# Zero-filling of the expert output buffer with a smaller tile and a later schedule, plus re-timed output-weight set loads and routing steps

A Trainium2 kernel in Tile, reviewed for correctness before it was run.

## The reference

~~~python
import numpy as np
import jax
import jax.numpy as jnp
def _softmax(x, axis=-1):
    return jax.nn.softmax(x, axis=axis)
def _gelu(x):
    return jax.nn.gelu(x, approximate=True)
def _silu(x):
    return jax.nn.silu(x)
def _sigmoid(x):
    return jax.nn.sigmoid(x)
def _layernorm(x, axis=-1, eps=1e-05):
    m = jnp.mean(x, axis=axis, keepdims=True)
    v = jnp.var(x, axis=axis, keepdims=True)
    return (x - m) / jnp.sqrt(v + eps)
def _scatter_add(tgt, idx, src, axis=0):
    return tgt.at[idx].add(src)
def _segment_sum(src, seg, n):
    return jax.ops.segment_sum(src, seg, n)
kernel_name = 'mk_sandwich_d1_jaxref_r8_52352d'
def setup_inputs(seed: int=0):
    np.random.seed(seed)
    _w = jnp.asarray
    def _L0_attn_setup():
        import jax, jax.numpy as jnp
        import numpy as np
        import math
        B, T, E = (2, 256, 256)
        G, QPG, D = (4, 4, 128)
        def sinusoidal_pe(t, d, dtype):
            pos = jnp.arange(t, dtype=jnp.float32)[:, None]
            i = jnp.arange(0, d, 2, dtype=jnp.float32)
            inv_freq = jnp.exp(-(jnp.log(10000.0) * i / d))
            ang = pos * inv_freq
            pe = jnp.zeros((t, d), dtype=jnp.float32)
            pe = pe.at[:, 0::2].set(jnp.sin(ang)).at[:, 1::2].set(jnp.cos(ang))
            return pe.astype(dtype)
        key = jax.random.key(seed)
        ks = jax.random.split(key, 6)
        s = lambda fan_in: 1.0 / math.sqrt(fan_in)
        return {'x': jax.random.normal(ks[0], (B, T, E), dtype=jnp.float32), 'wq': jax.random.uniform(ks[1], (E, G * QPG * D), jnp.float32, -s(E), s(E)), 'bq': jax.random.uniform(ks[2], (G * QPG * D,), jnp.float32, -s(E), s(E)), 'wkv': jax.random.uniform(ks[3], (E, 2 * G * D), jnp.float32, -s(E), s(E)), 'bkv': jax.random.uniform(ks[4], (2 * G * D,), jnp.float32, -s(E), s(E)), 'wo': jax.random.uniform(ks[5], (G * QPG * D, E), jnp.float32, -s(G * QPG * D), s(G * QPG * D))}
    _L0_attn_in = _L0_attn_setup()
    def _L0_ffn_setup():
        import jax, jax.numpy as jnp
        import numpy as np
        H = 256
        F = 176
        E = 64
        TOP_K = 6
        CAP = 64
        SCALE = 1.0
        F_SH = 2 * F
        B, S = (1, 256)
        key = jax.random.key(seed)
        ks = jax.random.split(key, 8)
        s = 0.02
        return {'hidden_states': jax.random.normal(ks[0], (B, S, H), jnp.float32), 'gate_w': jax.random.normal(ks[1], (E, H), jnp.float32) * s, 'w_gate': jax.random.normal(ks[2], (E, H, F), jnp.float32) * s, 'w_up': jax.random.normal(ks[3], (E, H, F), jnp.float32) * s, 'w_down': jax.random.normal(ks[4], (E, F, H), jnp.float32) * s, 'sh_gate': jax.random.normal(ks[5], (F_SH, H), jnp.float32) * s, 'sh_up': jax.random.normal(ks[6], (F_SH, H), jnp.float32) * s, 'sh_down': jax.random.normal(ks[7], (H, F_SH), jnp.float32) * s}
    _L0_ffn_in = _L0_ffn_setup()
    _d = {'L0_attn_x': _L0_attn_in['x'], 'L0_attn_wq': _L0_attn_in['wq'], 'L0_attn_bq': _L0_attn_in['bq'], 'L0_attn_wkv': _L0_attn_in['wkv'], 'L0_attn_bkv': _L0_attn_in['bkv'], 'L0_attn_wo': _L0_attn_in['wo'], 'L0_ffn_gate_w': _L0_ffn_in['gate_w'], 'L0_ffn_w_gate': _L0_ffn_in['w_gate'], 'L0_ffn_w_up': _L0_ffn_in['w_up'], 'L0_ffn_w_down': _L0_ffn_in['w_down'], 'L0_ffn_sh_gate': _L0_ffn_in['sh_gate'], 'L0_ffn_sh_up': _L0_ffn_in['sh_up'], 'L0_ffn_sh_down': _L0_ffn_in['sh_down']}
    _x0 = _d['L0_attn_x']
    _d['L0_attn_x'] = jax.random.normal(jax.random.fold_in(jax.random.key(seed), 1), (8, 512, 256), dtype=_x0.dtype)
    del _x0
    return _d
def reference(L0_attn_x, L0_attn_wq, L0_attn_bq, L0_attn_wkv, L0_attn_bkv, L0_attn_wo, L0_ffn_gate_w, L0_ffn_w_gate, L0_ffn_w_up, L0_ffn_w_down, L0_ffn_sh_gate, L0_ffn_sh_up, L0_ffn_sh_down):
    def _L0_attn_ref(x, wq, bq, wkv, bkv, wo):
        import jax, jax.numpy as jnp
        import numpy as np
        import math
        B, T, E = (2, 256, 256)
        G, QPG, D = (4, 4, 128)
        def sinusoidal_pe(t, d, dtype):
            pos = jnp.arange(t, dtype=jnp.float32)[:, None]
            i = jnp.arange(0, d, 2, dtype=jnp.float32)
            inv_freq = jnp.exp(-(jnp.log(10000.0) * i / d))
            ang = pos * inv_freq
            pe = jnp.zeros((t, d), dtype=jnp.float32)
            pe = pe.at[:, 0::2].set(jnp.sin(ang)).at[:, 1::2].set(jnp.cos(ang))
            return pe.astype(dtype)
        b, t, e = x.shape
        q = (x @ wq + bq).reshape(b, t, G, QPG, D).transpose(0, 2, 3, 1, 4)
        kv = (x @ wkv + bkv).reshape(b, t, G, 1, 2 * D).transpose(0, 2, 3, 1, 4)
        k, v = (kv[..., :D], kv[..., D:])
        pe = sinusoidal_pe(t, D, x.dtype)
        q = q + pe
        k = k + pe
        scores = jnp.einsum('bgqtd,bgksd->bgqts', q, k) / math.sqrt(D)
        causal = jnp.tril(jnp.ones((t, t), dtype=bool))
        scores = jnp.where(causal, scores, -jnp.inf)
        probs = jax.nn.softmax(scores, axis=-1)
        out = jnp.einsum('bgqts,bgksd->btgqd', probs, v).reshape(b, t, G * QPG * D)
        return out @ wo
    def _L0_ffn_ref(hidden_states, gate_w, w_gate, w_up, w_down, sh_gate, sh_up, sh_down):
        import jax, jax.numpy as jnp
        import numpy as np
        H = 256
        F = 176
        E = 64
        TOP_K = 6
        CAP = 64
        SCALE = 1.0
        F_SH = 2 * F
        B, S = (1, 256)
        b, s, _ = hidden_states.shape
        x = hidden_states.reshape(-1, H)
        T = x.shape[0]
        logits = x.astype(jnp.float32) @ gate_w.astype(jnp.float32).T
        scores = jax.nn.softmax(logits, axis=-1)
        topk_w, topk_idx = jax.lax.top_k(scores, TOP_K)
        topk_w = topk_w * SCALE
        eid = topk_idx.reshape(-1)
        x_exp = jnp.repeat(x, TOP_K, axis=0)
        order = jnp.argsort(eid)
        eid_s = eid[order]
        counts = jnp.bincount(eid, length=E)
        starts = jnp.cumsum(counts) - counts
        pos = jnp.arange(T * TOP_K) - starts[eid_s]
        valid = pos < CAP
        pos_c = jnp.where(valid, pos, CAP)
        buf = jnp.zeros((E, CAP + 1, H), x.dtype).at[eid_s, pos_c].set(x_exp[order])
        g = jax.nn.silu(jnp.einsum('ech,ehf->ecf', buf, w_gate))
        u = jnp.einsum('ech,ehf->ecf', buf, w_up)
        d = jnp.einsum('ecf,efh->ech', g * u, w_down)
        out_s = jnp.where(valid[:, None], d[eid_s, pos_c], 0.0)
        out_exp = jnp.zeros_like(out_s).at[order].set(out_s)
        y = jnp.einsum('tkh,tk->th', out_exp.reshape(T, TOP_K, H), topk_w)
        y = y.astype(x.dtype).reshape(b, s, H)
        gs = jax.nn.silu(hidden_states @ sh_gate.T)
        us = hidden_states @ sh_up.T
        y = y + gs * us @ sh_down.T
        return y
    x = L0_attn_x
    x = x + _layernorm(_L0_attn_ref(_layernorm(x, axis=-1), L0_attn_wq, L0_attn_bq, L0_attn_wkv, L0_attn_bkv, L0_attn_wo), axis=-1)
    x = x + _layernorm(_L0_ffn_ref(_layernorm(x, axis=-1), L0_ffn_gate_w, L0_ffn_w_gate, L0_ffn_w_up, L0_ffn_w_down, L0_ffn_sh_gate, L0_ffn_sh_up, L0_ffn_sh_down), axis=-1)
    return x
_drawn_inputs = setup_inputs
def setup_inputs(seed=0):
    import zlib
    import numpy as np
    out = dict(_drawn_inputs(seed))
    spreads = {}
    factors = {'L0_attn_bq': 2.822,
     'L0_ffn_gate_w': 3.506,
     'L0_ffn_w_gate': 2.861,
     'L0_ffn_w_up': 2.748,
     'L0_ffn_w_down': 2.758}
    for name, (base, spread) in spreads.items():
        noise = np.random.default_rng([zlib.crc32(name.encode()), seed]).standard_normal(out[name].shape)
        drawn = base * np.exp(spread * noise) if base else spread * noise
        out[name] = jnp.asarray(drawn.astype(out[name].dtype))
    for name, factor in factors.items():
        out[name] = (out[name] * factor).astype(out[name].dtype)
    return out
~~~

## The kernel before

This version passed the check below.

Parts that the change does not touch are left out, as marked.

~~~python
import itertools
import math
from contextlib import ExitStack
import concourse.bass as bass
import concourse.tile as tile
from concourse import mybir
from concourse._compat import with_exitstack
from concourse.bass import ds, ts
from concourse.masks import make_identity
F32 = mybir.dt.float32
U32 = mybir.dt.uint32
I32 = mybir.dt.int32
BF16 = mybir.dt.bfloat16
AF = mybir.ActivationFunctionType
ALU = mybir.AluOpType
AX = mybir.AxisListType
P = 128
B, T, E = 8, 512, 256
NT = B * T
NI = T // P
BS = 32
HALF = P // 2
NB = 5
NC = E // P
G, QPG, D = 4, 4, 128
NH = G * QPG
NX, F, TOPK, CAP = 64, 176, 6, 64
FC = F // 2
NM = NX // 2
FSH = 2 * F
SH_CHUNKS = [(0, 128), (128, 128), (256, 96)]
EPS = 1e-5
NEG = -3.0e38
BIG = 3.0e38
ROW = E + NX
WARM = 14
EARLY = 5
ET_ROWS = EARLY * T
LROW = ROW + NX
TH = T // 2
JOINED_FROM, JOINED_TO = 2, (EARLY + 1) * G
CROSSED = range(1, B - 1)
@with_exitstack
def sandwich_kernel(ctx, tc, x, wq, bq_t, wkv, bk_t, bv, wo, gate_wt, w_gate, w_up, w_down,
                    sh_gate_t, sh_up_t, sh_down_t, pe_t, out):
    nc = tc.nc
    PSUM = bass.MemoryType.PSUM
    const = ctx.enter_context(tc.tile_pool(name="const", bufs=1))
    dram = ctx.enter_context(tc.tile_pool(name="dram", bufs=1, space=bass.MemoryType.DRAM))
    small = ctx.enter_context(tc.tile_pool(name="small", bufs=4))
    ps_s = ctx.enter_context(tc.tile_pool(name="ps_s", bufs=3, space=PSUM))
    ps_m = ctx.enter_context(tc.tile_pool(name="ps_m", bufs=3, space=PSUM))
    ps_o = ctx.enter_context(tc.tile_pool(name="ps_o", bufs=1, space=PSUM))
    ex_d = [dram.tile([P, QPG, NB * HALF], F32, tag=f"ex{n}_d", name=f"ex{n}_d") for n in range(2)]
    exr_d = [dram.tile([P, NI, NC * NI * BS], F32, tag=f"exr{n}_d", name=f"exr{n}_d") for n in range(2)]
    x1_d = dram.tile([NT, E], F32, tag="x1_d", name="x1_d")
    xg_d = dram.tile([ET_ROWS + 1, ROW], F32, tag="xg_d", name="xg_d")
    y_d = dram.tile([2 * (ET_ROWS + CAP), E], F32, tag="y_d", name="y_d")
    lxg_d = dram.tile([NT - ET_ROWS, LROW], F32, tag="lxg_d", name="lxg_d")
    ly_d = dram.tile([NT - ET_ROWS, E], F32, tag="ly_d", name="ly_d")
    ws_d = [dram.tile([P, 3, 2, P], F32, tag=f"ws{g}_d", name=f"ws{g}_d") for g in range(G)]
    wc_d = [dram.tile([P, 4, 2, P], F32, tag=f"wc{g}_d", name=f"wc{g}_d") for g in range(G)]
    def bank(shape, name):
        return ps_m.tile(shape, F32, tag="m", name=name)
    ident = const.tile([P, P], F32, tag="ident", name="ident")
    make_identity(nc, ident)
    mhalf = const.tile([P, NI], F32, tag="mhalf", name="mhalf")
    nc.gpsimd.memset(mhalf, -0.5)
    mhalf_abs = const.tile([P, NI], F32, tag="mhalf_abs", name="mhalf_abs")
    nc.gpsimd.memset(mhalf_abs, 0.5)
    def norm_scales(tiles, name, order=range(NI)):
        n = len(tiles)
        st = small.tile([P, n, 6], F32, tag="st", name=f"st_{name}")
# ... lines 74 to 76 left out
    def scales_of(st, n, name):
        mv = small.tile([P, n, 2], F32, tag="mv", name=f"mv_{name}")
        for i in range(n):
            nc.vector.bn_aggr(mv[:, i, :], st[:, i, :])
        ve = small.tile([P, n], F32, tag="ve", name=f"ve_{name}")
        nc.vector.tensor_scalar_add(ve, mv[:, :, 1], EPS)
        rs = small.tile([P, n], F32, tag="rs", name=f"rs_{name}")
        nc.gpsimd.tensor_tensor(rs, ve, mhalf[:, :n], ALU.pow)
        return mv, rs
    def shifts(mv, rs, name):
        shift = small.tile([P, NI], F32, tag="shift", name=f"shift_{name}")
# ... lines 88 to 101 left out
    def transpose_rows(dst, rows, name):
        for c in range(NC):
            pt = ps_s.tile([P, T], F32, tag="s", name=f"pt_{name}_{c}")
# ... lines 105 to 117 left out
    def in_order(xt, c):
        return xt[:, c, :] if len(xt.shape) == 3 else xt[:, :, c, :, :].rearrange("p a i t -> p i a t")
    def as_taken(out, xt):
        return out if len(xt.shape) == 3 else out.rearrange("p (i a t) -> p i a t", i=NI, a=NI)
    with ExitStack() as part:
        def pool(name, bufs):
            return part.enter_context(tc.tile_pool(name=name, bufs=bufs))
        wpool = pool("weights", 1)
        p1 = pool("p1", 1)
        p2 = pool("p2", 2)
        p3 = pool("p3", 2)
        ET = mybir.EngineType
        order = ExitStack()
        order.enter_context(tc.manual_schedule(engines={ET.PE, ET.DVE, ET.Activation, ET.Pool, ET.SP}))
        def load(ap, shape, name):
            t = wpool.tile(shape, F32, tag=name, name=name)
            nc.sync.dma_start(out=t, in_=ap)
            return t
        def load_x(b):
            t = p2.tile([P, NI, E], F32, tag="x", name=f"x_{b}")
# ... lines 138 to 145 left out
        warm = ps_s.tile([P, T], F32, tag="s", name="warm")
        for n in range(WARM):
            nc.tensor.matmul(warm[:, :P], lhsT=ident, rhs=ident, start=True, stop=True)
        wkv_sb = wpool.tile([P, NC, G, 2, D], F32, tag="wkv_sb", name="wkv_sb")
        for c in range(NC):
            (nc.sync, nc.scalar)[c].dma_start(out=wkv_sb[:, c], in_=wkv[ts(c, P), :].rearrange("p (g k d) -> p g k d", g=G, k=2))
        wq_first = wpool.tile([P, NC, QPG * D], F32, tag="wq_sb0", name="wq_sb0")
        nc.scalar.dma_start(out=wq_first, in_=wq[:, : QPG * D].rearrange("(c p) n -> p c n", p=P))
        bk_sb = load(bk_t, [D, G], "bk_sb")
        bq_sb = load(bq_t, [D, NH], "bq_sb")
        pe_sb = load(pe_t, [D, T], "pe_sb")
        bv_sb = load(bv.rearrange("(g d) -> d g", d=D), [D, G], "bv_sb")
# ... lines 158 to 160 left out
        def load_whole(n):
            t = whole[n] = wpool.tile([D, QPG, E], F32, tag="wc", name=f"wo_{n}")
            nc.sync.dma_start(out=t, in_=wo.rearrange("(h d) e -> d h e", d=D)[:, ts(n % G, QPG), :])
        load_whole(0)
        partial = wpool.tile([P, 2, 7, P], F32, tag="partial", name="partial")
        sg_sb, su_sb = [wpool.tile([P, NC, FSH + NX // 2], F32, tag=name, name=name) for name in ("sg_sb", "su_sb")]
# ... lines 167 to 170 left out
        sd_sb = wpool.tile([P, len(SH_CHUNKS), E], F32, tag="sd_sb", name="sd_sb")
        for n, (f0, fw) in enumerate(SH_CHUNKS):
            nc.sync.dma_start(out=sd_sb[:fw, n, :], in_=sh_down_t[ds(f0, fw), :])
        mask = wpool.tile([P, T], F32, tag="mask", name="mask")
# ... lines 175 to 179 left out
        weighed = [wpool.tile([P, NB + 1, NI, 2, BS], F32, tag=f"e{at}", name=f"e{at}") for at in range(2)]
        identb = wpool.tile([P, P], BF16, tag="identb", name="identb")
        nc.vector.tensor_copy(identb, ident)
        sorting = p3.tile([P, 2 * (CAP + T // 2) + T // 2], F32, tag="wgu_late", name="sorting", bufs=1)
        keyrow = sorting[:, 2 * (CAP + T // 2) :]
        offs = wpool.tile([P, 1], F32, tag="offs", name="offs")
        own = wpool.tile([P, 1], F32, tag="own", name="own")
        ones = wpool.tile([P, P], BF16, tag="ones", name="ones")
        upto = wpool.tile([P, P], BF16, tag="upto", name="upto")
        places = wpool.tile([P, CAP], F32, tag="places", name="places")
        turn = wpool.tile([1, NM], F32, tag="turn", name="turn")
        def constants():
# ... lines 192 to 194 left out
            for odd in range(2):
                nc.gpsimd.memset(offs[ts(odd, CAP), :], float(NT + odd * (ET_ROWS + CAP)))
                nc.gpsimd.iota(own[ts(odd, CAP), :], pattern=[[0, 1]], base=0, channel_multiplier=1,
                               allow_small_or_imprecise_dtypes=True)
# ... lines 199 to 204 left out
            nc.gpsimd.iota(turn, pattern=[[-1, NM]], base=NM, channel_multiplier=0,
                           allow_small_or_imprecise_dtypes=True)
            for e in weighed:
                nc.gpsimd.memset(e, 0.0)
        def zeros():
            zero = p1.tile([P, ROW], F32, tag="hid", name="zero")
            nc.gpsimd.memset(zero, 0.0)
            nc.sync.dma_start(out=xg_d[ET_ROWS : ET_ROWS + 1, :], in_=zero[0:1, :])
            nc.sync.dma_start(out=y_d[ET_ROWS : ET_ROWS + CAP, :], in_=zero[:CAP, :E])
            yield
            for r in range(ET_ROWS + CAP, 2 * (ET_ROWS + CAP), P):
                n = min(P, 2 * (ET_ROWS + CAP) - r)
                nc.sync.dma_start(out=y_d[r : r + n, :], in_=zero[:n, :E])
                yield
        NK = B * NH
        seqs = {}
        live = {}
        po = {}
        def prepare(b):
            s = seqs[b] = {"kt": {}, "v": {}}
            def rows():
                s["x"] = load_x(b) if b else x_first
            def scales():
                s["scales"] = norm_scales(tiles_of(s["x"]), f"a{b}")
            def normal():
                mv, rs = s.pop("scales")
                s["xn"] = p1.tile([P, NI, E], F32, tag="xn", name=f"xn_{b}")
                for i in range(NI):
                    normalize(s["xn"][:, i, :], s["x"][:, i, :], mv, rs, i)
            def turn():
                if 0 < b <= EARLY + 1:
                    blocks = p1.tile([P, NI, NC, NI, BS], F32, tag="y", name=f"xb_a{b}")
                    def rows():
                        s["rows"] = p1.tile([P, NI, NC, NI, BS], F32, tag="y", name=f"xr_a{b}")
# ... lines 239 to 241 left out
                s["xnt"] = p2.tile([P, NC, T], F32, tag="xnt", name=f"xnt_{b}")
                transpose_rows(s["xnt"], s["xn"], f"a{b}")
            def sort():
                s["xnt"] = p2.tile([P, NC, T], F32, tag="xnt", name=f"xnt_{b}")
# ... lines 246 to 253 left out
        def keys(b, g):
# ... lines 255 to 258 left out
            kt = s["kt"][g] = p2.tile([D, T], F32, tag="kt", name=f"kt_{b}_{g}")
            nc.vector.scalar_tensor_tensor(kt, pk, bk_sb[:, g : g + 1], pe_sb, ALU.add, ALU.add)
        def values(b, g, n):
            s = seqs[b]
            if n == 0:
                s["v"][g] = p2.tile([P, NI, D], F32, tag="v", name=f"v_{b}_{g}")
# ... lines 265 to 270 left out
        def group_step(k):
            b, n = divmod(k, NH)
            g, step = n // QPG + 1, n % QPG
            b, g = (b, g) if g < G else (b + 1, 0)
# ... lines 275 to 280 left out
        def units_of(k):
            b, n = divmod(k, NH)
            g, m = divmod(n, NI)
            return b, g, m, ((NI * 2 - 1 - m, NB + 1), (m, 2))
# ... lines 285 to 287 left out
        def queries(k):
# ... lines 289 to 292 left out
            if not pair:
                halves[half] = p2.tile([D, 2 * NI, QPG, BS], F32, tag="qt", name=f"qt_{half}")
# ... lines 295 to 307 left out
        def join_heads(g):
            t = p3.tile([P, 4, 2, D], F32, tag="wgu" if g >= 2 else "wd", name=f"heads_{g}")
# ... lines 310 to 318 left out
        def join_rows(b):
            (x11, x12), (x21, x22) = [sides_of(seqs[b]["xnt"], c) for c in range(NC)]
            if "rows" not in joined:
                joined["rows"] = p3.tile([P, 4, 2, P], F32, tag="wd_late", name="rows_joined", bufs=1)
# ... lines 323 to 332 left out
        def ask(k):
            group, pair = k // QPG + 1, k % QPG // 2
            b, g = divmod(group, G)
            if pair == 0:
                for half in (2 * group, 2 * group + 1):
                    halves[half] = p2.tile([D, 2 * NI, QPG, BS], F32, tag="qt" if group % 2 else "rows",
# ... lines 339 to 353 left out
            l["r"] = r = [p3.tile([D, 2, P], F32, tag=tag, name=f"{tag}_{k}") for tag in ("gxt", "ht")]
# ... lines 355 to 371 left out
        def ask_rest(k):
            l = asked[k]
            third = ps_s.tile([P, 2, P], F32, tag="s", name=f"third_{k}")
# ... lines 375 to 383 left out
        def rows_at(k):
            flat = p2.tile([P, NB * 2 * P], F32, tag="rows", name=f"by_rows_{k}")
# ... lines 386 to 401 left out
        def scores(k, q):
            b, g, m, _ = units_of(k)
            if k not in live:
                live[k] = {"least": small.tile([P, NI], F32, tag="least", name=f"least_{k}"),
                           "total": small.tile([P, NI], F32, tag="total", name=f"total_{k}")}
            l, row = live[k], rows_of_scores(k, q)[2]
            w = (row + 1) * BS
            at = row - NI if m >= 2 else row % (2 * NI)
            psc = ps_s.tile([P, T], F32, tag="s", name=f"psc_{k}_{q}")
            nc.tensor.matmul(psc[:, :w], lhsT=halves[k // 2][:, at, :, :].rearrange("d h t -> d (h t)"),
                             rhs=seqs[b]["kt"][g][:, :w], start=True, stop=True)
            e = blocks_of(k, q)
            nc.vector.tensor_tensor_reduce(
                out=e, in0=psc[:, :w].rearrange("p (c t) -> p c t", t=BS),
                in1=mask[:, T - w :].rearrange("p (c t) -> p c t", t=BS), scale=-1.0 / math.sqrt(D), scalar=BIG,
                op0=ALU.add, op1=ALU.min, accum_out=l["least"][:, q : q + 1])
            nc.scalar.activation(e, e, AF.Exp, bias=l["least"][:, q : q + 1], scale=-1.0,
                                 accum_out=l["total"][:, q : q + 1])
        def weigh(k):
            l = live[k]
            recip = small.tile([P, NI], F32, tag="recip", name=f"recip_{k}")
# ... lines 423 to 433 left out
        def turned(k):
            eb = p2.tile([P, NI, NB, 2, BS], F32, tag="eb", name=f"eb_{k}")
# ... lines 436 to 439 left out
            for h in range(QPG):
                nc.sync.dma_start(out=ex[:, h, :].rearrange("(a s) f -> s a f", s=BS),
                                  in_=eb[ts(h, BS)].rearrange("s a j r t -> s a (j r t)"))
            while readings:
                readings.pop()()
            l = live[k]
            l["et"] = p2.tile([P, QPG, NB, HALF], F32, tag="et", name=f"et_{k}")
            nc.sync.dma_start(out=l["et"].rearrange("s h j f -> s (h j f)"), in_=ex.rearrange("p h f -> p (h f)"))
            while next_rows:
                next_rows.pop()()
        def turned_at_once(k, evictions=(on_act, on_dve) * 2):
            l = live[k]
            et = l["et"] = p2.tile([P, QPG, NB, HALF], F32, tag="et", name=f"et_{k}")
# ... lines 453 to 455 left out
            for n in range(0, len(terms), NI):
                some = terms[n : n + NI]
                pt = ps_s.tile([P, NI, QPG, BS], F32, tag="s", name=f"pe_{k}_{n}")
                for at, e in enumerate(some):
                    nc.tensor.transpose(pt[:, at, :, :].rearrange("p h t -> p (h t)"), e, ident)
                evictions[n // NI](rows[:, n : n + len(some), :, :], pt[:, : len(some), :, :])
        def mix(k):
# ... lines 463 to 471 left out
            if k % 2 == 0:
                tag = "ac" if b == B - 1 and k % 4 else "ao"
                results[k // 2] = p2.tile([D, 2, QPG, P], F32, tag=tag, name=f"ao_{k}", bufs=1)
# ... lines 475 to 484 left out
        def project(j, i):
            b, n = divmod(j, 2 * G)
            if n == 0 and i == 0:
                po[b] = [ps_o.tile([P, 2, E], F32, tag=f"o{n}", name=f"po_{b}_{n}") for n in range(2)]
# ... lines 489 to 493 left out
        def blocks_of_whole(t):
            return t.rearrange("d (n k) (u e) -> d k u n e", k=2, u=2)
        def make_sets(g):
            w = blocks_of_whole(whole[g])
            t = p1.tile([P, 4, 2, P], F32, tag="xt2", name=f"sets_{g}")
            for k in range(2):
                nc.scalar.dma_start(out=ws_d[g][:, k], in_=w[:, k, 0])
            nc.scalar.dma_start(out=wc_d[g][:, 0], in_=w[:, 1, 1])
            nc.gpsimd.tensor_sub(t[:, 0], w[:, 0, 1], w[:, 0, 0])
            nc.gpsimd.tensor_sub(t[:, 1], w[:, 1, 1], t[:, 0])
            yield
            nc.gpsimd.tensor_sub(t[:, 2], w[:, 1, 1], w[:, 0, 1])
            nc.gpsimd.tensor_sub(t[:, 3], w[:, 1, 0], t[:, 1])
            yield
            nc.scalar.dma_start(out=wc_d[g][:, 1:], in_=t[:, :3])
            nc.scalar.dma_start(out=ws_d[g][:, 2], in_=t[:, 3])
            yield
        def load_set(n, which):
            d, count = (ws_d, wc_d)[which][n % G], (3, 4)[which]
            if n % 2 and n < (EARLY + 1) * G - 1:
                homes = [((p3, "gx"), (p3, "gx"), (p3, "gx")), ((p3, "dd"), (p3, "dd"), (p3, "dd"), (p2, "gt"))][which]
                tiles = []
                for k, (q, tag) in enumerate(homes):
                    t = q.tile([P, 2, P], F32, tag=tag, name=f"set{which}_{n}_{k}", bufs=3 if q is p3 else 1)
                    nc.sync.dma_start(out=t.rearrange("p n e -> p (n e)"), in_=d[:, k].rearrange("p n e -> p (n e)"))
                    tiles.append(t)
            else:
                t = wpool.tile([P, count, 2, P], F32, tag=("ws", "wc")[which], name=f"set{which}_{n}")
# ... lines 522 to 528 left out
        def cross(j):
            x11, x12, x21, x22 = sides_of_results(j)
            t = crossed[j] = p2.tile([D, 4, 2, P], F32, tag="ac", name=f"crossed_{j}", bufs=1)
# ... lines 532 to 535 left out
        def multiply(j, factors, name, tag):
            bank_ = ps_o.tile([P, len(factors[0]), P], F32, tag=tag, name=f"{name}_{j}")
# ... lines 538 to 557 left out
        def combine(b, odd):
            t = partial[:, odd]
            if not odd:
                outs[b] = p1.tile([P, NI, E], F32, tag="xn", name=f"o_{b}")
# ... lines 562 to 565 left out
            nc.gpsimd.tensor_add(t[:, 3], t[:, 4], t[:, 3])
            nc.gpsimd.tensor_add(second, t[:, 2:5:2], t[:, 6:7].to_broadcast([P, 2, P]))
            nc.gpsimd.tensor_add(first[:, 1], t[:, 5], t[:, 3])
        def projected(k):
# ... lines 570 to 573 left out
        def projections(k):
            j, odd, b, n, last = projected(k)
            if j < 0:
                return
            if b not in CROSSED:
                for i in () if odd else tiles_at(j):
                    project(j, i)
            elif not odd:
                straight(j)
            elif not last:
                across(j)
        def projections_before(k):
            j, odd, b, n, last = projected(k)
            if b in CROSSED and not odd:
                cross(j)
        def projections_behind(k):
            j, odd, b, n, last = projected(k)
            if b in CROSSED:
                if not odd:
                    add_up(j, 0)
                elif not last:
                    add_up(j, 1)
                if last and not odd:
                    across(j)
        def projections_end(k):
            j, odd, b, n, last = projected(k)
            if b in CROSSED:
                if last and not odd:
                    add_up(j, 1)
                if n == 2 * G - 2 and odd:
# ... lines 604 to 614 left out
        def route(b, xg, l):
# ... lines 616 to 619 left out
            most = small.tile([P, NI], F32, tag="most", name=f"most_{b}")
            nc.vector.tensor_reduce(most, pg, AX.X, ALU.max, negate=True)
            sc = p1.tile([P, NI, NX], F32, tag="sc", name=f"sc_{b}")
            total = small.tile([P, NI], F32, tag="gtotal", name=f"gtotal_{b}")
# ... lines 624 to 627 left out
            recip = small.tile([P, NI], F32, tag="grecip", name=f"grecip_{b}")
            nc.vector.reciprocal(recip, total)
            top = small.tile([P, NI, 8], F32, tag="top", name=f"top_{b}")
            left = p1.tile([P, NI, NX], F32, tag="sc", name=f"left_{b}")
# ... lines 632 to 640 left out
            chosen = p1.tile([P, NI, NX], BF16, tag="chosen", name=f"chosen_{b}")
            nc.vector.tensor_scalar(chosen, left, 0.0, None, ALU.is_lt)
            if b >= EARLY:
# ... lines 644 to 651 left out
                at = table["places"] = p1.tile([P, NI, NX], F32, tag="sc", name=f"places_{b}")
                nc.vector.tensor_add(at, pp[:, :NI, :], base.unsqueeze(1).to_broadcast([P, NI, NX]))
                nc.vector.tensor_mul(at, at, chosen)
                if b + 1 < B:
                    table["base"] = p1.tile([P, NX], F32, tag="base", name=f"base_{b + 1}", bufs=2)
                    nc.vector.tensor_add(table["base"], base, pp[:, NI, :])
                nc.sync.dma_start(out=rows_of(lxg_d, b * T - ET_ROWS)[:, :, :ROW], in_=xg)
                nc.sync.dma_start(out=rows_of(lxg_d, b * T - ET_ROWS)[:, :, ROW:], in_=at)
                yield
                return
# ... lines 662 to 676 left out
        def tables():
            room = p2.tile([P, T], F32, tag="gt", name="tables", bufs=1)
# ... lines 679 to 695 left out
            row = room[:, 5 * CAP + NM : 6 * CAP]
            nc.vector.tensor_scalar(row, pk, 0.0, float(ET_ROWS - NT), ALU.is_equal, ALU.mult)
            nc.vector.tensor_sub(row, row, pk)
            idx = p1.tile([P, NM, 2], U32, tag="idx", name="idx")
# ... lines 700 to 702 left out
        def free_slots():
            first, both = table["first"], table["room"][:NX, : 2 * CAP]
            nc.vector.tensor_scalar(both[:, :CAP], first, 0.0, None, ALU.is_gt)
            taken = p1.tile([NX, 1], F32, tag="taken", name="taken_sum")
# ... lines 707 to 710 left out
            room = p1.tile([NX, 1], F32, tag="room", name="room")
# ... lines 712 to 716 left out
            table["base"] = p1.tile([P, NX], F32, tag="base", name=f"base_{EARLY}", bufs=2)
# ... lines 718 to 731 left out
            work = table["work"] = p1.tile([1, 1 + NM], I32, tag="work", name="work")
# ... lines 733 to 736 left out
        def start_pair(m):
            l = pairs[m] = {"m": m}
            l["gx"] = p3.tile([P, ROW], F32, tag="gx", name=f"gx_{m}", bufs=3)
# ... lines 740 to 742 left out
        def load_gate_up(key):
            l, queue = pairs[key], nc.sync if key == "late" else nc.scalar
            m = l["m"]
            l["wgu"] = p3.tile([P, 2, 2, 2, F], F32, name=f"wgu_{key}", **l.get("wgu_at", {"tag": "wgu"}))
# ... lines 747 to 749 left out
        def load_down(key):
            l, queue = pairs[key], nc.sync if key == "late" else nc.scalar
            m = l["m"]
            l["wd"] = p3.tile([FC, 2, 2, E], F32, name=f"wd_{key}", **l.get("wd_at", {"tag": "wd"}))
            queue.dma_start(out=l["wd"].rearrange("p e c h -> p e (c h)"),
                            in_=w_down[ds(m * 2, 2)].rearrange("e (p c) h -> p e (c h)", p=FC))
        def turn_rows(key):
            l = pairs[key]
            pt = ps_s.tile([P, 2, P], F32, tag="s", name=f"ptx_{key}")
# ... lines 759 to 761 left out
            l["gxt"] = p3.tile([P, 2, P], F32, tag="gxt", name=f"gxt_{key}")
            on_dve(l["gxt"], pt)
            l["gw"] = p3.tile([P, 2], F32, tag="gw", name=f"gw_{key}", bufs=4)
            nc.vector.tensor_copy(l["gw"], l["gx"][:, E + 2 * key : E + 2 * key + 2])
        def gate_up(key):
# ... lines 767 to 772 left out
            l["hid"] = p3.tile([P, F], F32, tag="xhid", name=f"hid_{key}")
# ... lines 774 to 780 left out
        def turn_hidden(key):
            l = pairs[key]
            pt = ps_s.tile([P, 2, P], F32, tag="s", name=f"pth_{key}")
# ... lines 784 to 786 left out
            l["ht"] = p3.tile([FC, 2, P], F32, tag="ht", name=f"ht_{key}")
            on_dve(l["ht"], pt[:FC])
        def down(key):
# ... lines 790 to 795 left out
            dd = l["dd"] = p3.tile([P, E], F32, tag="dd", name=f"dd_{key}", bufs=3)
# ... lines 797 to 802 left out
        def scatter(m):
            nc.gpsimd.indirect_dma_start(
                out=y_d[:, :], out_offset=bass.IndirectOffsetOnAxis(ap=table["idx"][:, m, 1:2], axis=0),
                in_=pairs.pop(m)["dd"], in_offset=None, compute_op=ALU.add)
        def marks(m, scores, places_, name, pool, tag):
            at = small.tile([P, 2, NI, 2], F32, tag="at", name=f"at_{name}")
            for n, t in enumerate((places_, scores)):
                nc.vector.tensor_copy(at[:, n, :, :], t[:, :, ds(m * 2, 2)])
            t = pool.tile([P, 2, NI, 2, CAP], F32, tag=tag, name=f"marks_{name}")
            shape = [P, NI, 2, CAP]
            nc.vector.tensor_tensor(t[:, 0], at[:, 0].unsqueeze(3).to_broadcast(shape),
                                    places.unsqueeze(1).unsqueeze(1).to_broadcast(shape), ALU.is_equal)
            nc.vector.tensor_tensor(t[:, 1], t[:, 0], at[:, 1].unsqueeze(3).to_broadcast(shape), ALU.mult)
            return t[:, 0].rearrange("p i e c -> p i (e c)"), t[:, 1].rearrange("p i e c -> p i (e c)")
        def gather(key, parts):
            pt = ps_s.tile([P, 2, P], F32, tag="s", name=f"ptx_{key}")
# ... lines 819 to 823 left out
            gxt = pairs[key]["gxt"] = p3.tile([P, 2, P], F32, tag="gxt", name=f"gxt_{key}")
            on_dve(gxt, pt)
        def turn_scores(marked, name, pool, tag, bufs=None):
            pt = ps_s.tile([P, T], F32, tag="s", name=f"pgt_{name}")
            for i in range(NI):
                nc.tensor.transpose(pt[:, ts(i, P)], marked[:, i, :], ident)
            gt = pool.tile([P, T], F32, tag=tag, name=f"gt_{name}", bufs=bufs)
# ... lines 831 to 854 left out
        def output(b, y, x1):
            mv, rs = norm_scales(tiles_of(y), f"y{b}")
            shift = small.tile([P, NI], F32, tag="shift", name=f"shift_y{b}")
# ... lines 858 to 867 left out
        def finish(b, tags):
            ys = [q.tile([P, NI, E], F32, tag=tag, name=f"y{n}_{b}") for n, (q, tag) in enumerate(tags[:2])]
            for k in range(2):
                nc.scalar.dma_start(out=ys[k], in_=rows_of(y_d, k * (ET_ROWS + CAP) + b * T))
                yield
            x1 = residual(b, *tags[2])
# ... lines 874 to 877 left out
        def residual(b, q, tag):
            x1 = q.tile([P, NI, E], F32, tag=tag, name=f"x1_{b}")
            nc.sync.dma_start(out=x1, in_=rows_of(x1_d, b * T))
            return x1
        def shared(b, xt2, l, tags="mmmmmm"):
            hid = p1.tile([P, len(SH_CHUNKS), T], F32, tag="hid", name=f"hid_{b}")
# ... lines 884 to 889 left out
            def late(py):
                l["y"] = p1.tile([P, NI, E], F32, tag="y", name=f"y_{b}")
                for i in range(NI):
                    nc.tensor.matmul(py[i // 2][:, i % 2, :], lhsT=l["gt"][:, ts(i, P)], rhs=l["dd"], start=False,
                                     stop=True, skip_group_check=True)
                    if i % 2:
                        on_act(l["y"][:, i - 1 : i + 1, :], py[i // 2])
                nc.sync.dma_start(out=rows_of(ly_d, b * T - ET_ROWS), in_=l["y"])
            l |= {"late": late, "part": part, "hidden": lambda n: todo.pop(n)()}
            for n, (f0, fw) in reversed(list(enumerate(SH_CHUNKS))):
                mw = min(P, fw + NX // 2)
                pgu = []
                for w_sb, name in ((sg_sb, "psg"), (su_sb, "psu")):
                    tag = next(tags)
                    pp = (bank([P, T], f"{name}_{b}_{n}") if tag == "m" else
                          ps_s.tile([P, T], F32, tag=tag, name=f"{name}_{b}_{n}"))
# ... lines 906 to 909 left out
                gs = (p2.tile([P, T], F32, tag="qt", name=f"gs_{b}_{n}") if b == B - 2 and n == 0 else
                      p2.tile([P, T], F32, tag="gs", name=f"gs_{b}_{n}", bufs=1))
                if b < B - 1:
                    nc.scalar.activation(gs[:fw, :], pgu[0][:fw, :], AF.Tanh, scale=0.5)
                if fw < P:
                    l["lg"] = p1.tile([NX, T], F32, tag="y", name=f"lg_{b}")
# ... lines 916 to 923 left out
                yield
                if b != B - 2 or n == 2:
                    todo.pop(n)()
                    yield
# ... lines 928 to 933 left out
            y = l["y"] = p1.tile([P, NI, E], F32, tag="y", name=f"y_{b}")
# ... lines 935 to 943 left out
            yield
            nc.sync.dma_start(out=rows_of(y_d, b * T) if b < EARLY else rows_of(ly_d, b * T - ET_ROWS), in_=y)
            yield
        def feed_forward(b):
            xt, sums = seqs[b]["x"], po.pop(b, None)
            l = {}
            def copies():
                if b in CROSSED:
                    combine(b, 1)
                    l["o"] = outs.pop(b)
                    return
                l["o"] = p1.tile([P, NI, E], F32, tag="xn", name=f"o_{b}")
# ... lines 956 to 971 left out
            def rows():
                mv, rs = l.pop("scales")
                l["xg"] = p1.tile([P, NI, ROW], F32, tag="xg", name=f"xg_{b}")
# ... lines 975 to 980 left out
            def turn():
                if b < EARLY - 1:
                    l["xt2"] = p1.tile([P, NI, NC, NI, BS], F32, tag="xt2", name=f"xt2_{b}")
                    blocks = p1.tile([P, NI, NC, NI, BS], F32, tag="xn", name=f"xb_f{b}")
                    exchange_rows(lambda: l["xt2"], l["xg"], blocks, exr_d[1])
                    return
                l["xt2"] = p1.tile([P, NC, T], F32, tag="xt2", name=f"xt2_{b}")
# ... lines 988 to 991 left out
            def shared_gate():
                l["f"] = shared(b, l["xt2"], l, "mmmmss" if b == B - 2 else "msmsms")
                next(l["f"])
            def go(which, n=1):
                return lambda: [next(l[which]) for _ in range(n)]
            steps = {
                "2D": copies, "3M": lambda: scales(l["o"], "o"), "4A": residual_sums,
                "5M": lambda: scales(xt, "f"), "5B": store, "6A": rows,
                "6M": turn, "7A": shared_gate, "7B": go("f"), "8A": gate,
                "8D": go("r"), "9D": go("r"),
            }
            def choice_behind(steps):
                choose, then = steps.pop("8D"), steps.get("9A", lambda: None)
                return steps | {"9A": lambda: (choose(), then())}
            if b == B - 2:
                steps["6D"] = steps.pop("6M")
            if b < B - 2:
                steps |= {"9A": go("f"), "9B": go("f"), "11A": go("f"), "11B": go("f")}
            if b < EARLY:
                steps |= {"10A": go("r"), "10D": go("r", 2),
                          "11D": go("r", 2), "12A": go("f"), "12D": go("r", 2), "13A": go("f"), "13D": go("r", 2)}
                steps["7M"], steps["7D"] = steps.pop("7A"), steps.pop("7B")
                if b == EARLY - 1:
                    steps["6D"] = steps.pop("6M")
                    return choice_behind(steps)
                steps = choice_behind(steps)
                return {
                    f"{int(at[:-1]) + (int(at[:-1]) > 6)}{at[-1]}": step for at, step in steps.items()}
            def mark():
                l["marks"] = marks(table["m"], l["xg"][:, :, E:ROW], table["places"], b, p1, "y")
            def gather_rows():
# ... lines 1023 to 1031 left out
            steps = choice_behind(steps) | {
                "10A": go("r"), "10B": mark, "10D": gather_rows, "11D": lambda: gate_up("late"),
                "12A": lambda: gate_up_hidden("late"), "12D": lambda: turn_hidden("late"), "13A": down_late,
            }
            if b < B - 2:
                return steps | {"13B": go("f"), "13D": lambda: [next(l["f"]), begin_output()],
                                "14B": go("out"), "15A": go("out")}
            steps["l"] = l
            steps["shared"], steps["output"] = go("f"), lambda: next(l["out"]) if "out" in l else begin_output()
            return steps
        def last_part(before):
# ... lines 1043 to 1048 left out
            xt2 = p2.tile([P, NC, T], F32, tag="rows", name=f"xt2_{b}")
            st = small.tile([P, NI, 6], F32, tag="st", name=f"st_f{b}")
# ... lines 1051 to 1055 left out
            py6 = [ps_o.tile([P, 2, E], F32, tag=f"o{n}", name=f"py_{b - 1}_{n}") for n in range(2)]
# ... lines 1057 to 1060 left out
            xg = p1.tile([P, NI, ROW], F32, tag="xg", name=f"xg_{b}")
# ... lines 1062 to 1089 left out
            py = l["py"] = [ps_o.tile([P, 2, E], F32, tag=f"o{n}", name=f"py_{b}_{n}") for n in range(2)]
# ... lines 1091 to 1104 left out
        def last_output(py, x1):
            b = B - 1
            root = small.tile([P, NI], F32, tag="root", name="root_first")
            nc.scalar.sqrt(root, mhalf_abs)
            st = small.tile([P, NI, 6], F32, tag="st", name=f"st_y{b}")
            mv = small.tile([P, NI, 2], F32, tag="mv", name=f"mv_y{b}")
# ... lines 1111 to 1114 left out
            ve = small.tile([P, NI], F32, tag="ve", name=f"ve_y{b}")
            nc.vector.tensor_scalar_add(ve, mv[:, :, 1], EPS)
            root = small.tile([P, NI], F32, tag="root", name=f"root_y{b}")
            nc.scalar.sqrt(root, ve)
            down = small.tile([P, NI], F32, tag="shift", name=f"down_y{b}")
            nc.vector.tensor_scalar_mul(down, mv[:, :, 0], -1.0)
            y = p2.tile([P, NI, E], F32, tag="xnt", name=f"y_{b}")
# ... lines 1122 to 1125 left out
            rs = small.tile([P, NI], F32, tag="rs", name=f"rs_y{b}")
# ... lines 1127 to 1131 left out
        EARLY_TAGS = [(p3, "wgu"), (p3, "wd")]
        FINISHED_AT = (1, 2, 5, 6, 8)
        def finish_early():
            rows = [finish(b, EARLY_TAGS + [[(p1, "xn"), (p2, "xnt")][b % 2]]) for b in range(EARLY)]
            def at(n, mixed):
                for b, first in reversed(list(enumerate(FINISHED_AT))):
                    if first <= n <= first + 3 if mixed else n in (first, first + 2):
                        next(rows[b])
            return at
        units = list(prepare(0))
        assert len(units) == 4
# ... lines 1143 to 1148 left out
        queries(0)
        queries(1)
        values(0, 0, 0)
        values(0, 0, 1)
        behind, ahead, making = {}, iter(()), iter(())
        loads = {}
        for n in range(CROSSED[0] * G, (CROSSED[-1] + 1) * G):
            if n >= (EARLY + 1) * G - 1:
                at = (NI * n + 2, NI * n + 3)
            else:
                at = [n // G * NH + first for first in ((0, 2), (4, 5), (8, 11), (12, 13))[n % G]]
            for which, first in enumerate(at):
                loads.setdefault(first, []).append((n, which))
        routed, zeroing = experts(), zeros()
        twice, finishing = False, 0
        FIRST_FREE = (EARLY + 1) * NH + 6
        def side(s, place):
            behind.pop(f"{s}{place}", lambda: None)()
        for k in range(NK):
            b, s = divmod(k, NH)
            active = k >= EARLY * NH + 14
            if k == NK - 5:
                rows_at(NK - 2)
# ... lines 1172 to 1178 left out
            if 0 <= k - 1 < NK - 2:
                turned(k - 1)
            if twice and not finishing:
                next(routed, None)
            scores(k, 1)
# ... lines 1184 to 1186 left out
            if in_pairs(k - 2):
                answer_fourth(k - 2)
            quiet = in_pairs(k) and not (b and s in ((10, 12) if b < EARLY else (12,)))
            if quiet:
                projections(k)
# ... lines 1192 to 1200 left out
            side(s, "A")
            if k < NK - 1 and not quiet:
                projections(k)
            side(s, "B")
            asked_for = {2: (4, 5), 3: (6,), 4: (7,)}.get(k, (k + 2,) if JOINED_TO * QPG <= k + 2 < NK else ())
            if active and s == 3:
                for q in asked_for:
                    queries(q)
                asked_for = ()
            if active and not finishing:
                next(routed, None)
            if s == 9 and b <= EARLY + 1:
# ... lines 1213 to 1215 left out
            if in_pairs(k):
                if not quiet:
                    ask(k)
                ask_sum(k)
# ... lines 1220 to 1226 left out
                group_step(3)
            projections_behind(k)
            if k >= 2:
                mix(k - 2)
            if in_pairs(k - 1):
                ask_fourth(k - 1)
            if b <= EARLY and s == 8:
                next(ahead)()
            if active and not finishing:
                next(routed, None)
            for _ in range((0, 0, 1, 1, 1, 1, 0, 0, 0, 0, 0, 0, 2, 2, 2, 2, 2, 2, 2, 2, 2, 1, 1)[k] if k < NH + 7 else 0):
                next(zeroing, None)
            if k in (1, 4, 7, 10):
                join_heads({1: 2, 4: 3, 7: 0, 10: 1}[k])
            if k == 2 or s == 11 and b < EARLY:
                join_rows(b + 1 if s == 11 else 0)
            if k == FIRST_FREE:
                work = table["work"]
                table["rest"] = nc.values_load(work[0:1, 0:1], min_val=0, max_val=NM - 1)
                table["m"] = nc.values_load(work[0:1, 1:2], (ET.DVE, ET.SP), min_val=0, max_val=NM - 1)
                pairs["late"] = {"m": table["m"], "wgu_at": {"tag": "wgu_late", "bufs": 1},
                                 "wd_at": {"tag": "wd_late", "bufs": 1}}
                load_gate_up("late")
            if k == FIRST_FREE + 2:
                load_down("late")
            if s == 2 and b:
                behind = feed_forward(b - 1)
            projections_end(k)
            if k % NI == 0 and 1 <= k // NI <= G:
                making = make_sets(k // NI - 1)
            next(making, None)
            for n, which in loads.get(k, ()):
                load_set(n, which)
            if k % NI == 2 and k // NI and k // NH not in CROSSED:
                load_whole(k // NI)
            side(s, "D")
            if s == 6 and b == EARLY + 1:
                ahead = prepare(b + 1)
            if s in ((6, 8, 9) if b == EARLY + 1 else (10,) if b <= EARLY else ()):
                next(ahead)()
            if k not in (2, 3):
                group_step(k)
            twice = active and k > EARLY * NH + NH
            if twice and not finishing:
                next(routed, None)
            if finishing:
                finish_at(k - finishing, False)
            if active and not finishing and "all" in pairs:
                finish_at, finishing = finish_early(), k
        mix(NK - 2)
# ... lines 1277 to 1284 left out
        with tc.For_i(0, table["rest"], 1) as n:
# ... lines 1286 to 1290 left out
            for b in range(EARLY, B):
                q, tag = [(p1, "hid"), (wpool, "e0"), (wpool, "e1")][b - EARLY]
                xg = q.tile([P, NI, LROW], F32, tag=tag, name=f"rest_xg_{b}")
                nc.sync.dma_start(out=xg, in_=rows_of(lxg_d, b * T - ET_ROWS))
                q, tag = [(p1, "y"), (p2, "x"), (p1, "xt2")][b - EARLY]
                mark, marked = marks(m, xg[:, :, E:ROW], xg[:, :, ROW:], f"rest_{b}", q, tag)
# ... lines 1297 to 1306 left out
            for b in range(EARLY, B - 1):
                y = p2.tile([P, NI, E], F32, tag="xnt", name=f"rest_y_{b}")
                nc.sync.dma_start(out=y, in_=rows_of(ly_d, b * T - ET_ROWS))
                for i in range(NI):
                    py = bank([P, E], f"rest_py_{b}_{i}")
                    nc.tensor.matmul(py, lhsT=gts[b - EARLY][:, ts(i, P)], rhs=pairs["late"]["dd"], start=True, stop=True)
                    nc.vector.tensor_add(y[:, i, :], y[:, i, :], py)
                nc.sync.dma_start(out=rows_of(ly_d, b * T - ET_ROWS), in_=y)
                for _ in output(b, y, residual(b, p1, "xn")):
                    pass
# ... lines 1317 to 1326 left out
def kernel(**inputs):
# ... lines 1328 to 1332 left out
    ins = {
        "x": a["L0_attn_x"].reshape(NT, E),
        "wq": a["L0_attn_wq"],
        "bq_t": a["L0_attn_bq"].reshape(NH, D).T,
        "wkv": a["L0_attn_wkv"],
        "bk_t": bkv[:, 0].T,
# ... lines 1339 to 1351 left out
    for name, v in ins.items():
        v = np.ascontiguousarray(v)
        arrays[f"in_{name}"] = v
        args.append(nc.dram_tensor(f"in_{name}", v.shape, mybir.dt.from_np(v.dtype), kind="ExternalInput").ap())
    args.append(nc.dram_tensor("out_dram", (NT, E), F32, kind="ExternalOutput").ap())
# ... lines 1357 to 1361 left out
~~~

## The change

The zero-fill of the second half of `y_d` moves off the wide `hid` tile onto a small `xhid` tile of [128, 176]. It writes flat chunks of up to two tiles through a broadcast source, and is spread over late steps of batches 1 to 3 so that the early SP queue is free. Output-weight sets and whole blocks are loaded closer to their use, `make_sets` does its four subtractions in one step, and one routing step moves from 11D to 12B. Results should not change; only queue pressure and overlap should.

~~~diff
--- before.py
+++ after.py
@@ -211,11 +211,24 @@
             nc.gpsimd.memset(zero, 0.0)
             nc.sync.dma_start(out=xg_d[ET_ROWS : ET_ROWS + 1, :], in_=zero[0:1, :])
             nc.sync.dma_start(out=y_d[ET_ROWS : ET_ROWS + CAP, :], in_=zero[:CAP, :E])
             yield
-            for r in range(ET_ROWS + CAP, 2 * (ET_ROWS + CAP), P):
-                n = min(P, 2 * (ET_ROWS + CAP) - r)
-                nc.sync.dma_start(out=y_d[r : r + n, :], in_=zero[:n, :E])
+            zero = p3.tile([P, F], F32, tag="xhid", name="zero_rest")
+            nc.gpsimd.memset(zero, 0.0)
+            yield
+            rest = y_d[ET_ROWS + CAP :, :].rearrange("r e -> (r e)")
+            size = rest.shape[0]
+            first = 0
+            while first < size:
+                n = min(2, (size - first) // (P * F))
+                if n:
+                    nc.sync.dma_start(out=rest[first : first + P * n * F].rearrange("(p n f) -> p n f", p=P, n=n),
+                                      in_=zero.unsqueeze(1).to_broadcast([P, n, F]))
+                    first += P * n * F
+                else:
+                    n = (size - first) // P
+                    nc.sync.dma_start(out=rest[first : first + P * n].rearrange("(p f) -> p f", p=P), in_=zero[:, :n])
+                    first += P * n
                 yield
         NK = B * NH
         seqs = {}
         live = {}
@@ -500,9 +513,8 @@
                 nc.scalar.dma_start(out=ws_d[g][:, k], in_=w[:, k, 0])
             nc.scalar.dma_start(out=wc_d[g][:, 0], in_=w[:, 1, 1])
             nc.gpsimd.tensor_sub(t[:, 0], w[:, 0, 1], w[:, 0, 0])
             nc.gpsimd.tensor_sub(t[:, 1], w[:, 1, 1], t[:, 0])
-            yield
             nc.gpsimd.tensor_sub(t[:, 2], w[:, 1, 1], w[:, 0, 1])
             nc.gpsimd.tensor_sub(t[:, 3], w[:, 1, 0], t[:, 1])
             yield
             nc.scalar.dma_start(out=wc_d[g][:, 1:], in_=t[:, :3])
@@ -1008,9 +1020,10 @@
             if b < B - 2:
                 steps |= {"9A": go("f"), "9B": go("f"), "11A": go("f"), "11B": go("f")}
             if b < EARLY:
                 steps |= {"10A": go("r"), "10D": go("r", 2),
-                          "11D": go("r", 2), "12A": go("f"), "12D": go("r", 2), "13A": go("f"), "13D": go("r", 2)}
+                          "11D": go("r"), "12A": go("f"), "12B": go("r"), "12D": go("r", 2), "13A": go("f"),
+                          "13D": go("r", 2)}
                 steps["7M"], steps["7D"] = steps.pop("7A"), steps.pop("7B")
                 if b == EARLY - 1:
                     steps["6D"] = steps.pop("6M")
                     return choice_behind(steps)
@@ -1155,9 +1168,9 @@
         for n in range(CROSSED[0] * G, (CROSSED[-1] + 1) * G):
             if n >= (EARLY + 1) * G - 1:
                 at = (NI * n + 2, NI * n + 3)
             else:
-                at = [n // G * NH + first for first in ((0, 2), (4, 5), (8, 11), (12, 13))[n % G]]
+                at = [n // G * NH + first for first in ((0, 1 if n > G else 2), (4, 8), (11, 12), (13, 14))[n % G]]
             for which, first in enumerate(at):
                 loads.setdefault(first, []).append((n, which))
         routed, zeroing = experts(), zeros()
         twice, finishing = False, 0
@@ -1233,9 +1246,9 @@
             if b <= EARLY and s == 8:
                 next(ahead)()
             if active and not finishing:
                 next(routed, None)
-            for _ in range((0, 0, 1, 1, 1, 1, 0, 0, 0, 0, 0, 0, 2, 2, 2, 2, 2, 2, 2, 2, 2, 1, 1)[k] if k < NH + 7 else 0):
+            if k in (2, NH) or 1 <= b < EARLY - 1 and s >= 11:
                 next(zeroing, None)
             if k in (1, 4, 7, 10):
                 join_heads({1: 2, 4: 3, 7: 0, 10: 1}[k])
             if k == 2 or s == 11 and b < EARLY:
@@ -1256,9 +1269,9 @@
                 making = make_sets(k // NI - 1)
             next(making, None)
             for n, which in loads.get(k, ()):
                 load_set(n, which)
-            if k % NI == 2 and k // NI and k // NH not in CROSSED:
+            if k % NI == (2 if b else 3) and k // NI and b not in CROSSED:
                 load_whole(k // NI)
             side(s, "D")
             if s == 6 and b == EARLY + 1:
                 ahead = prepare(b + 1)
~~~

## The check

The check is the build for the chip, then a run in the instruction-level simulator with its race detector on. The run must end, and the outputs must be finite and agree with the reference within bounds. The ways it can end:

A. it passes
B. a data race: two accesses to the same memory (SBUF, PSUM or DRAM) that nothing orders, a PSUM bank conflict among them
C. a semaphore race: a wait that different increments can meet, or an increment or clear that is not ordered with a wait and can change what the wait sees
D. deadlock or hang: instructions wait on each other for ever, whether the build finds the cycle, the simulator stops, or the run times out
E. NaN or inf turns up in an output or on the way
F. wrong values: finite, but they differ from the reference by more than the check allows
G. a read of memory that was never written or still holds another tile's data, or an access out of bounds
H. the build refuses the kernel: no space, an operand or instruction that the hardware rules do not allow, or a check of the builder such as low-precision accumulation
I. the chip stops the program with an error

## The review, before the run

**Zero-fill: calls against steps (highest risk).** `y_d` has 2·(2560+64) = 5248 rows of 256. `rest = y_d[ET_ROWS + CAP :, :]` is 2624·256 = 671744 elements, and P·F is 128·176 = 22528. The loop therefore issues:
- 14 DMAs with n = 2, which bring `first` to 630784 and leave 40960;
- one DMA with n = 1, which leaves 18432;
- one remainder DMA of 128·144.

That is 16 DMAs. Two yields stand before them: one after the `hid` tile's two DMAs, one after the `zero_rest` memset. All 16 DMAs are out only after 18 `next` calls.

The calls come from `if k in (2, NH) or 1 <= b < EARLY - 1 and s >= 11`. `k in (2, NH)` gives 2. Batches 1, 2 and 3 with s = 11..15 give 15. The total is 17, so the sixteenth DMA is never emitted. `next(zeroing, None)` reports nothing, and no visible line drains the generator. The old tuple gave 24 calls for 22 steps and needed no drain.

The missing chunk is the last 18432 elements, which is rows 5176..5247. `finish(4)` with k = 1 loads `rows_of(y_d, k * (ET_ROWS + CAP) + b * T)`, rows 4672..5183. Rows 5176..5183 are among them: tokens 2552..2559, the last eight of batch 4. Rows 5184..5247 are the spare rows for odd experts.

`scatter` uses `compute_op=ALU.add`, so it cannot initialise these rows: it adds onto what is there. The Trainium skill's DMA page says that an accumulate reads its destination before writing it. Unwritten DRAM is NaN in the simulator. The NaN passes through the accumulate or straight into `finish`.

**Zero-fill: remaining points.**
- Shapes: 18432/128 = 144 ≤ 176, so `zero[:, :n]` is in bounds; the n = 1 and n = 2 rearranges match the broadcast source. Safe.
- `xhid`: two slots in p3, written at k = 16, last read at k = 63. The visible expert use starts at k ≥ 94. Safe.
- `hid`: now released after the k = 2 DMAs, before `shared` needs it. Safe.
- Ordering: zero writes and scatters meet on the same DRAM tile, so Tile orders them. `shared` writes only the first half for b < EARLY.

**Weight sets.** The visible dataflow puts straight products of group n at k = 4n+4 and 4n+6, and across products from 4n+5 to 4n+7; `projected` itself is not shown.
- For n < 23, n%4 = 0 loads at 4n and 4n+1 (4n+2 for n = 4); n%4 = 1 at 4n and 4n+4; n%4 = 2 at 4n+3 and 4n+4; n%4 = 3 at 4n+1 and 4n+2. Each load precedes its first use.
- For n < 23 the previous holder of the same parity ends by 4n−1, so no slot waits on a later reader.
- For n = 4, `wc` is taken at k = 18, after the last whole-block projection in that iteration.
- The last odd set before n = 23 is n = 21, used to k = 91, before `gx` and `dd` go to the experts.

**Whole blocks and `make_sets`.** In batch 0 the loads move to k = 7, 11 and 15. `make_sets` reads at 8, 12 and 16, and projection of group 1 cannot start before k = 8. The dropped yield only pulls two subtractions and the output DMAs forward. Safe.

**Routing step.** The number of `r` calls is unchanged: 11D loses one and 12B gains it. After renumbering it is 13B, which `side(s, "B")` serves, with no key collision. PSUM rotation against the hidden `route` lines is a small deadlock risk.

**Numerics.** Arithmetic is otherwise unchanged.

**Least trusted:** the condition around `next(zeroing, None)`, one call short. A drain in omitted lines would rescue it. The main doubt is whether the failure is reported as NaN or as a read of unwritten memory.

A 9%, B 3%, C 1%, D 4%, E 60%, F 4%, G 16%, H 2%, I 1%

Forecast: E

## The result

The version produced NaN or inf.

~~~text
NonfiniteError: y_d_78 has 2048 nan elements, 1.5625%
~~~

## The repair

A later version passed the same check. Against the failing version:

~~~diff
--- before.py
+++ after.py
@@ -1241,19 +1241,19 @@
             projections_behind(k)
             if k >= 2:
                 mix(k - 2)
             if in_pairs(k - 1):
                 ask_fourth(k - 1)
             if b <= EARLY and s == 8:
                 next(ahead)()
             if active and not finishing:
                 next(routed, None)
-            if k in (2, NH) or 1 <= b < EARLY - 1 and s >= 11:
+            if k in (2, NH) or 1 <= b < EARLY and s >= 11:
                 next(zeroing, None)
             if k in (1, 4, 7, 10):
                 join_heads({1: 2, 4: 3, 7: 0, 10: 1}[k])
             if k == 2 or s == 11 and b < EARLY:
                 join_rows(b + 1 if s == 11 else 0)
             if k == FIRST_FREE:
                 work = table["work"]
                 table["rest"] = nc.values_load(work[0:1, 0:1], min_val=0, max_val=NM - 1)
                 table["m"] = nc.values_load(work[0:1, 1:2], (ET.DVE, ET.SP), min_val=0, max_val=NM - 1)
~~~

## Why

The fault is a count. `zeros()` now needs more `next` calls than the loop makes, and `next(zeroing, None)` does not report that the generator was left unfinished.

**Calls needed.** `y_d` has 2·(2560+64) = 5248 rows of 256. `rest` starts at row 2624 and holds 671744 elements, and one unit `P * F` is 22528. The loop issues 14 DMAs with n = 2 (630784 elements), one with n = 1 (to 653312), and one remainder of 128·144 = 18432. That makes 16 DMAs. Two yields stand before them: one after the two `hid` DMAs and one after the `zero_rest` memset. The sixteenth DMA is issued by the 18th call.

**Calls made.** `if k in (2, NH) or 1 <= b < EARLY - 1 and s >= 11` fires at k = 2 and k = 16. It also fires for s = 11..15 of batches 1, 2 and 3, which is 15 calls. The total is 17. The last of them, at k = 63, issues the fifteenth DMA. The result shows that no omitted line drains the rest.

**What stays unwritten.** 653312 / 256 = 2552, so the missing piece is rows 2624 + 2552 = 5176 to 5247. `scatter` only adds to `y_d` with `compute_op=ALU.add`, so it cannot give those rows a first value.

**The message.** `finish(4)` with k = 1 loads `rows_of(y_d, k * (ET_ROWS + CAP) + b * T)` into a tile [128, 4, 256]. That is 512 rows from 4672 to 5183, or 131072 elements. Rows 5176..5183 fall inside: 8·256 = 2048 elements, and 2048 / 131072 = 1.5625%. Both numbers of the message match this access. The other second-half loads end at row 4671 or earlier, and the first-half loads stay below row 2560.

**The repair.** It changes one line, `EARLY - 1` to `EARLY`. Batch 4 adds five calls, so there are 22 against the 18 needed. The 18th falls at b = 4, s = 11 (k = 75) and writes the remainder. The calls after it find the generator finished or finish it. The visible expert work waits for `active`, k ≥ 94, so the zeros are issued before its accumulates. This supplies the missing data and does not merely quiet the check.

**Not wrong in themselves.** The smaller `xhid` tile, the flat chunks and the broadcast source remain in the passing version. So do the merged step of `make_sets`, the new set and whole-block load times, and the move of one routing step to 12B.

**Not settled.** The message names no instruction, so tying it to the load in `finish(4)` rests on the size match. Scatters came earlier and also read this half of `y_d`. Whether any of them met the unwritten rows, and why the check did not stop there, is not shown.

## On a chip

Yes, it would probably do harm: rows 5176..5183 would hold whatever that DRAM held before. By the Trainium skill's DMA page an accumulating DMA reads its destination and adds to it, so the old content would survive into the last eight tokens of batch 4. Nothing shown says what the memory would contain, so those eight tokens could come out wrong, or as NaN or inf, or right by luck if the bytes were zero.

## The review in hindsight

The forecast was right in letter and cause. The deciding step was to count both sides with numbers: "All 16 DMAs are out only after 18 `next` calls" against "The total is 17". It then located the hole, rows 5176..5247, and met it with the window of `finish(4)`. The eight rows it named, 5176..5183, hold 2048 elements, the number in the message.

The doubt it kept, "A drain in omitted lines would rescue it", was fair, since those lines cannot be read above; the result closes it. The chances given to NaN and to a read of unwritten memory reflect how the checker would name one event, not two theories. No other suspicion in the review turned out to matter, and the places it closed as safe are unchanged in the version that passed.

## What to carry to other kernels

When work is cut into generator steps and a schedule condition advances it, count the `next` calls the condition makes over all trips and compare them with the yields and issues, remainder step included. `next(g, None)` reports neither a shortfall nor a surplus, so a change to either the chunk size or the condition needs a fresh count of the calls made before the first use of the buffer, or an explicit drain ahead of that use. For a buffer that is only accumulated into, check that the initial fill reaches its last row, because the accumulate reads what is already there.
